# A change to a kernel

A Trainium2 kernel in Tile. Each change is traced through the code before it is run; then its result is given, and at the end why.

## The inputs

From the reference program:

~~~python
kernel_name = 'mk_gnn_preln_d2_gnn_r8_570a43'
~~~

The reference program's inputs, by name, type and shape:

~~~text
x: float32 [6250, 160]
src: int32 [100000]
dst: int32 [100000]
edge_attr_16: float32 [100000, 16]
edge_attr_4: float32 [100000, 4]
node_vec1: float32 [6250, 1]
L0_gnn_wm000: float32 [64, 1, 64]
L0_gnn_wm011: float32 [64, 1, 32]
L0_gnn_wm101: float32 [32, 1, 32]
L0_gnn_wm110: float32 [32, 1, 64]
L0_gnn_lm0: float32 [64, 64]
L0_gnn_lm1: float32 [32, 32]
L0_gnn_wu000: float32 [64, 64, 64]
L0_gnn_wu011: float32 [64, 32, 32]
L0_gnn_wu101: float32 [32, 64, 32]
L0_gnn_wu110: float32 [32, 32, 64]
L0_gnn_lu0: float32 [64, 64]
L0_gnn_lu1: float32 [32, 32]
L1_gnn_W_ss: float32 [64, 64]
L1_gnn_W_sv: float32 [64, 32]
L1_gnn_W_vs: float32 [32, 32]
L1_gnn_W_vv: float32 [32, 64]
L1_gnn_W_rad: float32 [160, 16]
L1_gnn_b_rad: float32 [160]
L1_gnn_L_s: float32 [64, 64]
L1_gnn_L_v: float32 [32, 32]
~~~

## The kernel

This version passes the check below. Parts that the changes do not touch are left out, as marked.

~~~python
import itertools
import math
from contextlib import ExitStack, nullcontext
import numpy as np
import concourse.bass as bass
import concourse.tile as tile
from concourse import mybir
from concourse.ap import dram_disjoint_views
from concourse.masks import make_identity
from concourse._compat import with_exitstack
F32 = mybir.dt.float32
I32 = mybir.dt.int32
# ... lines 13 to 15 left out
OP = mybir.AluOpType
PSUM = bass.MemoryType.PSUM
DRAM = bass.MemoryType.DRAM
P = 128
M0, M1 = 64, 32
V = 3 * M1
F = M0 + V
NT = 3
GB = 6
NTAB = 4
AHEAD = 3
WT = 12
BW = 25
# ... lines 29 to 35 stand in the diff
def pad_row(n):
    return n + P
@with_exitstack
def gnn_kernel(ctx: ExitStack, tc: tile.TileContext, a: dict, out: bass.AP):
    nc = tc.nc
    x = a["x"]
    N = x.shape[0]
    ET = a["src"].shape[1]
    E = ET * P
    T1W = F + M1 + 3 * M0
    oC1, oS1, oB1 = 0, M1, M1 + F
    ROWS = -(-(N + P + 1) // P) * P
# ... lines 48 to 55 stand in the diff
    agg = [dram.tile([ROWS, F], F32, name=f"wagg{j}") for j in range(2)]
    ident = const.tile([P, P], F32, name="ident")
    make_identity(nc, ident)
    zero = const.tile([P, 644], F32, name="zero")
    nc.gpsimd.memset(zero, 0.0)
    def weight(pool, name, scales=()):
        src = a[name]
        t = pool.tile(list(src.shape), F32, name="w_" + name)
        nc.scalar.dma_start(t, src)
        for lo, hi, s in scales:
            nc.vector.tensor_scalar_mul(t[:, lo:hi], t[:, lo:hi], s)
# ... lines 67 to 76 stand in the diff
        return t
    def iota(name, pattern, base, step, dtype=F32, pool=const):
        t = pool.tile([P] + [c for _, c in pattern], dtype, name=name)
        nc.gpsimd.iota(t, pattern=pattern, base=base, channel_multiplier=step,
                       allow_small_or_imprecise_dtypes=True)
# ... lines 82 to 88 stand in the diff
    nc.scalar.dma_start(pair_i, a["pairs"].to_broadcast([P, NP]))
    rel = const.tile([P, ET], F32, name="rel")
# ... lines 91 to 102 stand in the diff
        nc.vector.tensor_scalar_mul(r, src_f, 1.0 / BW)
        nc.vector.tensor_copy(q_i, r)
        nc.vector.tensor_copy(qb, q_i)
        nc.vector.scalar_tensor_tensor(r, qb, -float(BW), src_f, op0=OP.mult, op1=OP.add)
        nc.vector.tensor_single_scalar(r2, r, 0.0, op=OP.is_lt)
        nc.vector.tensor_sub(qb, qb, r2)
        nc.vector.tensor_single_scalar(r2, r, float(BW), op=OP.is_ge)
        nc.vector.tensor_add(qb, qb, r2)
        nc.vector.tensor_copy(q_i, qb)
        EP = -(-ET // 8) * 8
# ... lines 113 to 116 left out
        for j, (op, v) in enumerate(((OP.arith_shift_right, 4), (OP.bitwise_and, 15))):
            nc.vector.tensor_single_scalar(dig, q_i, v, op=op)
            nc.vector.tensor_copy(digb[:, :ET], dig)
            o = cp.tile([P, EP // 8, 16, 8], BF16, name="dig0") if j == 0 else \
                cp.tile([P, 16, EP // 8, 8], BF16, name="dig1")
# ... lines 122 to 131 left out
        nc.vector.tensor_reduce(same_t, ident.rearrange("p (h t) -> p t h", t=8), mybir.AxisListType.X, OP.add)
        same_h = cp.tile([P, 16], F32, name="same_h")
        nc.vector.tensor_reduce(same_h, idv, mybir.AxisListType.X, OP.add)
        cm = cp.tile([P, 16, 8], F32, name="cm")
# ... lines 136 to 142 stand in the diff
        cd = dram.tile([1, NBIN], F32, name="cd")
        nc.sync.dma_start(cd.rearrange("o (h l) -> (o h) l", h=16), cs)
        counts = cp.tile([P, NBIN], F32, name="counts")
        nc.sync.dma_start(counts, cd.to_broadcast([P, NBIN]))
# ... lines 147 to 149 left out
        nc.vector.tensor_tensor_scan(incl, counts, zb, 0.0, op0=OP.add, op1=OP.add)
        nc.vector.tensor_sub(start_f, incl, counts)
        nc.vector.tensor_copy(start_i, start_f[0:1])
        base_f = cp.tile([P, NW], F32, name="base_f")
# ... lines 154 to 166 stand in the diff
                                base_f[:, :ET // WT, None].to_broadcast([P, ET // WT, WT]), op=OP.subtract)
        if full < ET:
            nc.vector.tensor_scalar_sub(rel[:, full:], dst_f[:, full:], base_f[:, NW - 1:NW])
        nc.vector.tensor_tensor(r.rearrange("p (w t) -> p w t", t=WP), dst_f.rearrange("p (w t) -> p w t", t=WP),
# ... lines 171 to 177 stand in the diff
        nc.vector.tensor_sub(near[:, :NW - 2], base_f[:, 2:], base_f[:, :NW - 2])
        nc.vector.tensor_single_scalar(near[:, :NW - 2], near[:, :NW - 2], float(P), op=OP.is_lt)
        nc.vector.tensor_single_scalar(zb[:, :NB], counts[:, :NB], float(CAP), op=OP.is_gt)
        tot = cp.tile([P, 3], F32, name="tot")
        nc.vector.tensor_reduce(tot[:, 0:1], bad, mybir.AxisListType.X, OP.add)
        nc.vector.tensor_reduce(tot[:, 1:2], near[:, :NW - 2], mybir.AxisListType.X, OP.add)
# ... lines 184 to 224 stand in the diff
        w = flat.shape[1]
# ... lines 226 to 280 stand in the diff
            big = s.enter_context(tc.tile_pool(name="sb", bufs=2))
            pool = s.enter_context(tc.tile_pool(name="se", bufs=3))
            deep = s.enter_context(tc.tile_pool(name="sd", bufs=8))
            pc = s.enter_context(tc.tile_pool(name="spc", bufs=4, space=PSUM))
            pm = s.enter_context(tc.tile_pool(name="spm", bufs=2, space=PSUM))
# ... lines 286 to 305 left out
            G = 2 * WP
            CB = 4 * G
            blk = None
            for t0 in range(0, ET, G):
# ... lines 310 to 335 stand in the diff
                        j = t - t0
                        hot = deep.tile([P, NBIN], F16, name="hot")
                        nc.vector.tensor_scalar(hot, binb, qb[:, t:t + 1], None, op0=OP.is_equal)
                        rank = pc.tile([P, NBIN], F32, name="rank")
# ... lines 340 to 355 left out
    def update():
        with ExitStack() as s:
# ... lines 358 to 363 left out
            py = s.enter_context(tc.tile_pool(name="py", bufs=4, space=PSUM))
            pu = s.enter_context(tc.tile_pool(name="pu", bufs=1, space=PSUM))
            pt = s.enter_context(tc.tile_pool(name="pt", bufs=2, space=PSUM))
# ... lines 367 to 373 left out
            w1 = scaled("f1", f1)
            lu0 = scaled("flu0", c8)
            lu1 = scaled("lu1", c32)
            n0 = weight(wp, "fn0", [(0, 32, i3 * c8 * i2), (32, 96, c8 * i2)])
            n1 = weight(wp, "n1", [(0, 288, i3 * c32 * i2)])
            s1 = wp.tile([P, 28 + M1], F32, name="s1")
# ... lines 380 to 385 stand in the diff
            nc.gpsimd.iota(node, pattern=[[BW, 4], [1, 32]], base=0, channel_multiplier=0,
                           allow_small_or_imprecise_dtypes=True)
            nc.gpsimd.memset(node[:, :, BW:], -1.0)
            quad = wp.tile([P, 4, BW], F32, name="quad")
            nc.vector.tensor_copy(quad, ident.rearrange("p (b n) -> p b n", b=4)[:, :, 0:BW])
            def sums(r0, n, into):
                blocks = []
                for q in range(0, n // BW, 4):
# ... lines 394 to 396 left out
                    for b in range(nq):
                        with tc.issue_after(last[-1]) if last else nullcontext():
                            at = nc.sync.value_load(start_i[0:1, b0 + b:b0 + b + 1], min_val=0, max_val=E)
# ... lines 400 to 406 left out
                    p = pt.tile([P, 4 * P], F32, name="ptr")
# ... lines 408 to 411 left out
                    ag = pool.tile([P, 4, P], F32, name="ag", bufs=6)
# ... lines 413 to 421 left out
                for j in range(4):
                    p = pt.tile([P, 4 * P], F32, name="ptr")
                    for ag, c, nq in blocks:
                        nc.tensor.matmul(p[:, c:c + nq * BW], ag[:32 * nq, j],
                                         quad[:32 * nq, :nq].rearrange("p b n -> p (b n)"), start=True, stop=True)
                    t = two.tile([P, 4 * P], F32, name=f"a{j}")
                    nc.scalar.copy(t[:, :n], p[:, :n])
# ... lines 429 to 454 stand in the diff
                out1 = pu.tile([V, 4 * P], F32, name="out1")
                outs = (out0, out1)
                nc.tensor.matmul(out0[:M0, :n], lu0, x0[:, :n], start=True, stop=False)
                nc.tensor.matmul(out1[:, :n], lu1, x1[:, :n], start=True, stop=False)
                rounds = []
# ... lines 460 to 472 left out
                queue, xb = [], {}
                def second():
                    for pr, o, part, w in queue.pop(0):
                        k = o, part.start
                        left[k] -= 1
                        nc.tensor.matmul(outs[o][part, :n], w, pr[:, :n], start=k in fresh, stop=left[k] == 0)
                        fresh.discard(k)
                def times(one, other):
# ... lines 481 to 507 stand in the diff
                for _ in side:
                    pass
                u0 = pool.tile([P, 4 * P], F32, name="u0")
                u1 = pool.tile([V, 4 * P], F32, name="u1")
# ... lines 512 to 559 stand in the diff
    def windows():
        with ExitStack() as s:
# ... lines 562 to 564 left out
            once = s.enter_context(tc.tile_pool(name="wonce", bufs=1))
            pg = s.enter_context(tc.tile_pool(name="wpg", bufs=2, space=PSUM))
# ... lines 567 to 572 stand in the diff
                t0, nt = tiles[u]
                got[u] = gat.tile([P, NT, T1W], F32, name="wgot")
# ... lines 575 to 581 stand in the diff
            for u, (t0, nt) in enumerate(tiles):
                if u + AHEAD < len(tiles):
                    gather(u + AHEAD)
                w, first = t0 // WT, t0 % WT
# ... lines 586 to 591 left out
                q, half = t0 // GB, t0 % GB // NT
# ... lines 593 to 622 left out
                if t0 + nt - 1 == last:
                    o = pool.tile([P, F], F32, name="wo")
                    nc.scalar.copy(o, acc)
                    with tc.issue_after(wrote[-1]) if wrote else nullcontext():
                        row = nc.sync.value_load(base_i[0:1, w:w + 1], min_val=0, max_val=N - 1)
                    wrote.append(nc.sync.dma_start(agg[w % 2][bass.ds(row, P), :], o).ins)
    def last():
        with tc.tile_pool(name="fw", bufs=1) as wp, tc.tile_pool(name="f", bufs=3) as pool, \
# ... lines 631 to 653 stand in the diff
            keep = gs.enter_context(tc.tile_pool(name="gkeep", bufs=1))
            parts(const, keep)
    def parts(const, keep):
        T0W = 2 * F + M1 + 3 * M0
        T1W = F + M1 + 3 * M0
        oC0, oB0 = 2 * F, 2 * F + M1
        oC1, oB1 = F, F + M1
        NB = -(-N // P)
        NG = -(-NB // 4)
# ... lines 663 to 668 stand in the diff
        def weight(name, scales=()):
            src = a[name]
            t = const.tile(list(src.shape), F32, name="w_" + name)
            nc.scalar.dma_start(t, src)
            for lo, hi, s in scales:
                nc.vector.tensor_scalar_mul(t[:, lo:hi], t[:, lo:hi], s)
# ... lines 675 to 680 stand in the diff
            row = pwp.tile([P, P], F32, name="pwrow")
            for j in range(P):
# ... lines 683 to 687 left out
        groups = []
# ... lines 689 to 697 left out
        for tab, w in ((T0, T0W), (T1, T1W)):
# ... lines 699 to 701 left out
        with tc.tile_pool(name="a", bufs=2) as pool, tc.tile_pool(name="ap1", bufs=2, space=PSUM) as pt, \
                tc.tile_pool(name="ap2", bufs=2, space=PSUM) as pm:
            for g, r0, n, nb, rows in groups:
                xt = pool.tile([P, 4, F], F32, name="xt", bufs=3)
# ... lines 706 to 711 left out
                tt = pool.tile([P, 4, T0W], F32, name="tt")
                for b in range(nb):
                    c = slice(b * rows, (b + 1) * rows)
                    pp = pm.tile([P, 1024], F32, name="pp")
# ... lines 716 to 731 left out
                once = s.enter_context(tc.tile_pool(name="once", bufs=1))
# ... lines 733 to 763 left out
                        blocks[k] = ep.tile([GB * 16 + 1, CH, P], F32, name="blk")
# ... lines 765 to 809 left out
                    q = po.tile([P, NT, F + 1], F32, name="psum")
# ... lines 811 to 835 left out
            wp = s.enter_context(tc.tile_pool(name="wp", bufs=1))
# ... lines 837 to 839 left out
            py = s.enter_context(tc.tile_pool(name="py", bufs=4, space=PSUM))
            pu = s.enter_context(tc.tile_pool(name="pu", bufs=1, space=PSUM))
            pt = s.enter_context(tc.tile_pool(name="pt", bufs=2, space=PSUM))
# ... lines 843 to 857 left out
            pick = wp.tile([V, V, M1], F32, name="pick")
# ... lines 859 to 864 left out
            s0 = wp.tile([P, 62 + P], F32, name="s0")
# ... lines 866 to 887 left out
                    p = pt.tile([P, 4 * P], F32, name="ptr")
# ... lines 889 to 918 left out
                def second():
                    for pr, o, w in queue.pop(0):
                        left[o] -= 1
                        nc.tensor.matmul(outs[o][:, :cols], w, pr[:, :cols], start=False, stop=left[o] == 0)
# ... lines 923 to 937 left out
                u0 = pool.tile([M0, 4 * P], F32, name="u0")
                u1 = pool.tile([V, 4 * P], F32, name="u1")
# ... lines 940 to 942 left out
            def back(u0, u1, g, r0, n, nb, rows):
                h = hh[g]
                for b in range(nb):
                    c = slice(b * rows, (b + 1) * rows)
                    p = pt.tile([P, 4 * P], F32, name="ptr")
                    nc.tensor.transpose(p[:rows, 0:M0], u0[:, c], ident[:M0, :M0])
                    nc.tensor.transpose(p[:rows, M0:F], u1[:, c], ident[:V, :V])
                    nc.vector.tensor_add(xh[g][:rows, b], xh[g][:rows, b], p[:rows, 0:F])
                norm_relu(pool, xh[g], h, nb, rows)
                sT = transposed(pool, pt, h, nb, rows, 0, M0, "sT", "s")
                vT = transposed(pool, pt, h, nb, rows, M0, F, "vT", "s")
                tt = pool.tile([P, 4, T1W], F32, name="tt")
                for b in range(nb):
                    c = slice(b * rows, (b + 1) * rows)
                    p = pt.tile([P, 4 * P], F32, name="ptr")
                    for lo, lhs, w in ((0, sT, n0[:, 0:64]), (64, vT, n1[:, 0:96]),
                                       (160, sT, n0[:, 64:96]), (192, vT, n1[:, 96:288])):
                        nc.tensor.matmul(p[:rows, lo:lo + w.shape[1]], lhs[:, c], w, start=True, stop=True)
                    nc.scalar.copy(tt[:rows, b], p[:rows, :T1W])
                nc.sync.dma_start(rows_of(T1, r0, n, rows), tt[:rows, :nb])
# ... lines 963 to 970 left out
        ls = weight("ls", [(0, 64, c8)])
        lv = weight("lv", [(0, 96, c32)])
        edges(1)
        with tc.tile_pool(name="f", bufs=3) as pool, tc.tile_pool(name="fp1", bufs=2, space=PSUM) as pt, \
                tc.tile_pool(name="fp2", bufs=2, space=PSUM) as pm:
            for g, r0, n, nb, rows in groups:
# ... lines 977 to 980 left out
                sT = transposed(pool, pt, h, nb, rows, 0, M0, "sT", "s")
                vT = transposed(pool, pt, h, nb, rows, M0, F, "vT", "s")
                for b in range(nb):
                    c = slice(b * rows, (b + 1) * rows)
                    p = pm.tile([P, F], F32, name="pl")
                    nc.tensor.matmul(p[:rows, 0:M0], sT[:, c], ls, start=True, stop=True)
# ... lines 987 to 993 stand in the diff
        update()
        windows()
# ... lines 996 to 1074 left out
    back = np.empty_like(perm)
    back[perm] = np.arange(F)
    return np.ascontiguousarray(r.results[0]["out"][:, back])
~~~

## The check

Each version is built for the chip and then run in the instruction-level simulator with its race detector on. The run must end, and the outputs must be finite and agree with the reference within bounds. A version can fail by a data race, a semaphore race, a deadlock, NaN or inf, wrong values, a read of memory that it has not written, or a refusal by the build. The simulator fills memory that was never written with NaN and refuses most reads of bytes that still belong to an earlier tile. Tile gives a tile its slot at its first write; tiles of one tag take their slots in the order in which the code first writes them, while other ready work may be reordered; a deadlock over slots is found when the kernel is built. The race detector takes semaphore waits and drains, with what follows from them, as order. Queue order serves between TensorE's matmuls and transposes, except in the row-tile case below; on another engine it does not order a compute instruction's write after an earlier compute instruction's read, whatever the distance. It also counts as data races, when nothing orders them, two engines on one PSUM bank and 32-partition quadrant, reads included; two matmuls from different row tiles of one tiling mode into one bank and quadrant; and two Pool instructions in which different Q7 cores both read or both write the same 16 partitions, the cores being counted from each operand's start partition. A wait on an engine's compute instruction covers its earlier compute instructions. Most reads of SBUF or PSUM bytes last written under another tensor's name are refused, padding included.

## Change 1, to the kernel above

~~~diff
--- before.py
+++ after.py
@@ -29,7 +29,9 @@
 WP = 2
 NBIN = 256
 CAP = 512
-R = 125
+DW = 24
+GN = 500
+GP = 512
 NV = 16
 CW = 4
 EPS = 1e-5
@@ -48,8 +50,10 @@
     const = ctx.enter_context(tc.tile_pool(name="const", bufs=1))
     dram = ctx.enter_context(tc.tile_pool(name="dram", bufs=1, space=DRAM))
     T1 = dram.tile([ROWS, T1W], F32, name="T1")
-    T0 = dram.tile([N + BW, 5 * F], F32, name="T0s")
-    hT = dram.tile([F, N], F32, name="hT")
+    T0 = dram.tile([N + DW, 5 * F], F32, name="T0s")
+    NG = -(-N // GN)
+    hT = dram.tile([NG, F, GP], F32, name="hT")
+    hX = dram.tile([NG, 3, M0, GP], BF16, name="hX")
     xs = dram.tile([N, F], F32, name="xs")
     hs = dram.tile([N, F], F32, name="hs")
     msgs = dram.tile([E + CAP, F + 1], F32, name="msgs")
@@ -67,10 +71,10 @@
         return t
     i3, i2 = 1.0 / math.sqrt(3.0), 1.0 / math.sqrt(2.0)
     c96, c8, c32 = 1.0 / math.sqrt(96.0), 1.0 / 8.0, 1.0 / math.sqrt(32.0)
-    idx_i = {}
-    for n in ("dst", "src"):
-        idx_i[n] = const.tile([P, ET], I32, name=n + "_i")
-        nc.sync.dma_start(idx_i[n], a[n])
+    def index(pool, n):
+        t = pool.tile([P, ET], I32, name=n + "_i")
+        nc.sync.dma_start(t, a[n])
+        return t
     def edge_attr(pool):
         t = pool.tile([P, ET, 4], F32, name="attr")
         nc.sync.dma_start(t, a["attr4"])
@@ -82,7 +86,7 @@
         return t
     NW, NP = -(-ET // WT), -(-ET // WP)
     NB = N // BW
-    assert NB * BW == N and NB <= NBIN and ET % WP == 0
+    assert NB * BW == N and NB <= NBIN and ET % WP == 0 and GN % (4 * BW) == 0
     base_i = const.tile([P, NW], I32, name="base_i")
     nc.scalar.dma_start(base_i, a["heads"].to_broadcast([P, NW]))
     pair_i = const.tile([P, NP], I32, name="pair_i")
@@ -91,12 +95,13 @@
     lane = iota("lane", [[1, P]], 0, 0)
     fits_i = const.tile([1, 1], I32, name="fits_i")
     src_f = const.tile([P, ET], F32, name="src_f")
-    nc.vector.tensor_copy(src_f, idx_i["src"])
     qb = const.tile([P, ET], F32, name="qb")
     pairl = const.tile([P, NP], F32, name="pairl")
     start_f = const.tile([P, NBIN], F32, name="start_f")
     start_i = const.tile([1, NBIN], I32, name="start_i")
-    with tc.tile_pool(name="chk", bufs=1) as cp, tc.tile_pool(name="chkp", bufs=1, space=PSUM) as cpp:
+    def check(cp, cpp):
+        src_i, dst_i = index(cp, "src"), index(cp, "dst")
+        nc.vector.tensor_copy(src_f, src_i)
         q_i = cp.tile([P, ET], I32, name="q_i")
         r = cp.tile([P, ET], F32, name="r")
         r2 = cp.tile([P, ET], F32, name="r2")
@@ -136,7 +141,7 @@
         nc.vector.tensor_tensor(cm, cnt, same_t[:, None, :].to_broadcast([P, 16, 8]), op=OP.mult)
         cr = cp.tile([P, 16], F32, name="cr")
         nc.vector.tensor_reduce(cr, cm, mybir.AxisListType.X, OP.add)
-        cq = cpp.tile([16, 16], F32, name="cq")
+        cq = cpp.tile([16, 16], F32, name="cq", tag="small")
         nc.tensor.matmul(cq, same_h, cr, start=True, stop=True)
         cs = cp.tile([16, 16], F32, name="cs")
         nc.vector.tensor_copy(cs, cq)
@@ -154,13 +159,13 @@
         nc.vector.tensor_copy(base_f, base_i)
         pair_f = cp.tile([P, NP], F32, name="pair_f")
         nc.vector.tensor_copy(pair_f, pair_i)
-        five = iota("five", [[-5, BW - 1]], -5, 1, pool=cp)
+        five = iota("five", [[-5, DW - 1]], -5, 1, pool=cp)
         nc.vector.tensor_single_scalar(five, five, 0.0, op=OP.is_ge)
         node = cp.tile([P, 1], F32, name="node")
         nc.vector.tensor_reduce(node, five, mybir.AxisListType.X, OP.add)
         nc.vector.tensor_scalar_add(pairl, pair_f, node)
         dst_f = cp.tile([P, ET], F32, name="dst_f")
-        nc.vector.tensor_copy(dst_f, idx_i["dst"])
+        nc.vector.tensor_copy(dst_f, dst_i)
         full = ET // WT * WT
         nc.vector.tensor_tensor(rel[:, :full].rearrange("p (w t) -> p w t", t=WT),
                                 dst_f[:, :full].rearrange("p (w t) -> p w t", t=WT),
@@ -171,7 +176,7 @@
                                 pair_f[:, :, None].to_broadcast([P, NP, WP]), op=OP.subtract)
         bad = cp.tile([P, ET], F32, name="bad")
         nc.vector.tensor_single_scalar(bad, rel, 0.0, op=OP.is_lt)
-        for v, lim, op in ((rel, P - 1, OP.is_gt), (r, BW - 1, OP.is_gt), (r, 0, OP.is_lt)):
+        for v, lim, op in ((rel, P - 1, OP.is_gt), (r, DW - 1, OP.is_gt), (r, 0, OP.is_lt)):
             nc.vector.scalar_tensor_tensor(bad, v, float(lim), bad, op0=op, op1=OP.add)
         nc.vector.scalar_tensor_tensor(bad, dst_f, float(N), bad, op0=OP.is_lt, op1=OP.mult)
         near = cp.tile([P, NW], F32, name="near")
@@ -184,41 +189,41 @@
         nc.vector.tensor_reduce(tot[:, 2:3], zb[:, :NB], mybir.AxisListType.X, OP.add)
         one = cp.tile([P, 1], F32, name="one")
         nc.gpsimd.memset(one, 1.0)
-        fp = cpp.tile([1, 3], F32, name="fp")
+        fp = cpp.tile([1, 3], F32, name="fp", tag="small")
         nc.tensor.matmul(fp, one, tot, start=True, stop=True)
         fs = cp.tile([1, 1], F32, name="fs")
         nc.vector.tensor_reduce(fs, fp, mybir.AxisListType.X, OP.add)
         nc.vector.tensor_single_scalar(fits_i, fs, 0.0, op=OP.is_equal)
     def rows_of(t, r0, n, rows):
         return t[r0:r0 + n].rearrange("(b p) f -> p b f", p=rows)
-    def norm_relu(pool, xt, dst, nb, rows):
+    def norm_relu(pool, xt, dst, bl):
+        nb, most = len(bl), bl[0][1]
         mv = pool.tile([P, 4, 2], F32, name="mv")
         st = pool.tile([P, 4, 6], F32, name="st")
-        for b in range(nb):
+        if bl[-1][1] < most:
+            nc.gpsimd.memset(mv[:, nb - 1], 0.0)
+        for b, (_, rows) in enumerate(bl):
             nc.vector.bn_stats(st[:rows, b], xt[:rows, b])
             nc.vector.bn_aggr(mv[:rows, b], st[:rows, b])
         sd = pool.tile([P, 4], F32, name="sd")
-        nc.vector.tensor_scalar_add(sd[:rows, :nb], mv[:rows, :nb, 1], EPS)
-        nc.scalar.activation(sd[:rows, :nb], sd[:rows, :nb], AF.Sqrt)
+        nc.vector.tensor_scalar_add(sd[:most, :nb], mv[:most, :nb, 1], EPS)
+        nc.scalar.activation(sd[:most, :nb], sd[:most, :nb], AF.Sqrt)
         rs = pool.tile([P, 4], F32, name="rs")
-        nc.vector.reciprocal(rs[:rows, :nb], sd[:rows, :nb])
+        nc.vector.reciprocal(rs[:most, :nb], sd[:most, :nb])
         nm = pool.tile([P, 4], F32, name="nm")
-        nc.vector.scalar_tensor_tensor(nm[:rows, :nb], mv[:rows, :nb, 0], -1.0, rs[:rows, :nb],
+        nc.vector.scalar_tensor_tensor(nm[:most, :nb], mv[:most, :nb, 0], -1.0, rs[:most, :nb],
                                        op0=OP.mult, op1=OP.mult)
-        for b in range(nb):
+        for b, (_, rows) in enumerate(bl):
             nc.scalar.activation(dst[:rows, b], xt[:rows, b], AF.Relu,
                                  bias=nm[:rows, b:b + 1], scale=rs[:rows, b:b + 1])
-    def transposed(pool, psum, h, nb, rows, lo, hi, name, eng):
+    def transposed(pool, psum, h, bl, lo, hi, name):
         p = psum.tile([P, 4 * P], F32, name="ptr")
         w = hi - lo
-        for b in range(nb):
-            nc.tensor.transpose(p[:w, b * rows:(b + 1) * rows], h[:rows, b, lo:hi],
-                                ident[:rows, :rows])
+        for b, (c, rows) in enumerate(bl):
+            nc.tensor.transpose(p[:w, c:c + rows], h[:rows, b, lo:hi], ident[:rows, :rows])
         t = pool.tile([w, 4 * P], F32, name=name)
-        if eng == "v":
-            nc.vector.tensor_copy(t[:, :nb * rows], p[:w, :nb * rows])
-        else:
-            nc.scalar.copy(t[:, :nb * rows], p[:w, :nb * rows])
+        n = sum(bl[-1])
+        nc.scalar.copy(t[:, :n], p[:w, :n])
         return t
     def clear(tab):
         flat = tab.rearrange("(p r) f -> p (r f)", p=P)
@@ -226,55 +231,91 @@
         k = next(k for k in range(1, w) if w % k == 0 and w // k <= 640)
         nc.sync.dma_start(flat.rearrange("p (k c) -> p k c", k=k),
                           zero[:, None, :w // k].to_broadcast([P, k, w // k]))
-    groups = []
-    for r0 in range(0, N, 4 * R):
-        groups.append((r0, min(4 * R, N - r0), min(4 * R, N - r0) // R))
-    def tables():
+    def transfer(eng, tab, t, r0, n, store=False):
+        f = n // P
+        for lo, hi, rows in ((0, f, P), (f, f + 1, n - f * P)):
+            if hi > lo and rows:
+                d = rows_of(tab, r0 + lo * P, (hi - lo) * rows, rows)
+                if store:
+                    eng.dma_start(d, t[:rows, lo:hi])
+                else:
+                    eng.dma_start(t[:rows, lo:hi], d)
+    def blocks_of(n):
+        return [(c, min(P, n - c)) for c in range(0, n, P)]
+    groups = [(r0, min(GN, N - r0)) for r0 in range(0, N, GN)]
+    def tables(wp, pool, pt, pm):
         for lo in range(0, 5 * F, 400):
-            nc.scalar.dma_start(T0[N:N + BW, lo:lo + 400], zero[:BW, :400])
+            nc.scalar.dma_start(T0[N:N + DW, lo:lo + 400], zero[:DW, :400])
         for lo in range(N, ROWS, P):
             hi = min(lo + P, ROWS)
             nc.scalar.dma_start(T1[lo:hi, :], zero[:hi - lo, :T1W])
         nc.scalar.dma_start(msgs[E:E + CAP, :].rearrange("(p i) f -> p (i f)", p=P),
                             zero[:, :4 * (F + 1)])
-        with tc.tile_pool(name="aw", bufs=1) as wp, tc.tile_pool(name="a", bufs=2) as pool, \
-                tc.tile_pool(name="ap1", bufs=2, space=PSUM) as pt, \
-                tc.tile_pool(name="ap2", bufs=2, space=PSUM) as pm:
-            s0 = weight(wp, "fs0", [(0, 64, c8), (64, 160, c96)])
-            v0 = weight(wp, "fv0", [(0, 96, c32), (96, 192, c96), (192, 384, i3 * c96)])
-            stage = []
-            for i in range(2):
-                t = wp.tile([R, 22 * F + M0], F32, name=f"tt{i}")
-                nc.gpsimd.memset(t, 0.0)
-                stage.append(t)
-            for g, (r0, n, nb) in enumerate(groups):
-                xt = pool.tile([R, 4, F], F32, name="xt", bufs=3)
-                nc.sync.dma_start(xt[:, :nb], rows_of(x, r0, n, R))
-                h = pool.tile([R, 4, F], F32, name="h")
-                norm_relu(pool, xt, h, nb, R)
-                xo = pool.tile([R, 4, F], F32, name="xo")
-                nc.gpsimd.tensor_tensor(xo[:, :nb], xt[:, :nb], h[:, :nb], op=OP.add)
-                nc.sync.dma_start(rows_of(xs, r0, n, R), xo[:, :nb])
-                s = transposed(pool, pt, h, nb, R, 0, M0, "sT", "v")
-                v = transposed(pool, pt, h, nb, R, M0, F, "vT", "s")
-                nc.scalar.dma_start(hT[0:M0, r0:r0 + n], s[:, :n])
-                nc.scalar.dma_start(hT[M0:F, r0:r0 + n], v[:, :n])
-                tt = stage[g % 2]
-                tb = tt[:, :20 * F].rearrange("p (b j f) -> p b j f", b=4, j=5)
-                td = tt[:, 2 * F + M0:2 * F + M0 + 20 * F].rearrange("p (b c) -> p b c", b=4)
-                for b in range(nb):
-                    c = slice(b * R, (b + 1) * R)
-                    pp = pm.tile([P, 1024], F32, name="pp")
-                    nc.tensor.matmul(pp[:R, 0:160], s[:, c], s0, start=True, stop=True)
-                    nc.tensor.matmul(pp[:R, 512:896], v[:, c], v0, start=True, stop=True)
-                    nc.vector.tensor_copy(tb[:, b, 0:2, 0:M0], pp[:R, 0:128].rearrange("p (j f) -> p j f", j=2))
-                    nc.scalar.copy(tb[:, b, 0:2, M0:F], pp[:R, 512:704].rearrange("p (j f) -> p j f", j=2))
-                    nc.vector.tensor_copy(tb[:, b, 2:5, 0:M0], pp[:R, 704:896].rearrange("p (j f) -> p j f", j=3))
-                    nc.scalar.copy(td[:, b, 0:3 * 192].rearrange("p (k c) -> p k c", k=3)[:, :, 0:M1],
-                                   pp[:R, None, 128:160].to_broadcast([R, 3, M1]))
-                nc.sync.dma_start(rows_of(T0, r0, n, R), tt[:, :nb * 5 * F].rearrange("p (b c) -> p b c", b=nb))
-            for t in agg:
-                clear(t)
+        s0 = weight(wp, "fs0", [(0, 64, c8), (64, 160, c96)])
+        v0 = weight(wp, "fv0", [(0, 96, c32), (96, 192, c96), (192, 384, i3 * c96)])
+        stage = []
+        for i in range(3):
+            t = wp.tile([P, 22 * F + M0], F32, name=f"tt{i}")
+            nc.gpsimd.memset(t, 0.0)
+            stage.append(t)
+        starts = list(range(0, N, 4 * P))
+        xts = {}
+        def load(g):
+            xts[g] = pool.tile([P, 4, F], F32, name="xt", bufs=6)
+            transfer(nc.sync, x, xts[g], starts[g], min(4 * P, N - starts[g]))
+        for g in range(min(5, len(starts))):
+            load(g)
+        for g, r0 in enumerate(starts):
+            if g + 5 < len(starts):
+                load(g + 5)
+            n = min(4 * P, N - r0)
+            bl = blocks_of(n)
+            xt = xts.pop(g)
+            h = pool.tile([P, 4, F], F32, name="h")
+            norm_relu(pool, xt, h, bl)
+            xo = pool.tile([P, 4, F], F32, name="xo")
+            for b, (_, rows) in enumerate(bl):
+                nc.gpsimd.tensor_tensor(xo[:rows, b], xt[:rows, b], h[:rows, b], op=OP.add)
+            transfer(nc.gpsimd, xs, xo, r0, n, store=True)
+            ps = pt.tile([P, 4 * P], F32, name="ptr")
+            pv = pt.tile([P, 4 * P], F32, name="ptr")
+            for b, (c, rows) in enumerate(bl):
+                nc.tensor.transpose(ps[:M0, c:c + rows], h[:rows, b, 0:M0], ident[:rows, :rows])
+                nc.tensor.transpose(pv[:V, c:c + rows], h[:rows, b, M0:F], ident[:rows, :rows])
+            s = pool.tile([M0, 4 * P], F32, name="sT")
+            v = pool.tile([V, 4 * P], F32, name="vT")
+            nc.vector.tensor_copy(s[:, :n], ps[:M0, :n])
+            nc.scalar.copy(v[:, :n], pv[:V, :n])
+            parts = [pool.tile([M0, 4 * P], BF16, name=f"s{j}") for j in range(3)]
+            rest = pool.tile([M0, 4 * P], F32, name="rest")
+            nc.scalar.copy(parts[0][:, :n], ps[:M0, :n])
+            nc.gpsimd.tensor_tensor(rest[:, :n], s[:, :n], parts[0][:, :n], op=OP.subtract)
+            nc.gpsimd.tensor_copy(parts[1][:, :n], rest[:, :n])
+            nc.gpsimd.tensor_tensor(parts[2][:, :n], rest[:, :n], parts[1][:, :n], op=OP.subtract)
+            cut = min(-r0 % GN, n)
+            for lo, hi in ((0, cut), (cut, n)):
+                if hi > lo:
+                    q, c = divmod(r0 + lo, GN)
+                    nc.scalar.dma_start(hT[q, 0:M0, c:c + hi - lo], s[:, lo:hi])
+                    nc.scalar.dma_start(hT[q, M0:F, c:c + hi - lo], v[:, lo:hi])
+                    for j in range(3):
+                        nc.gpsimd.dma_start(hX[q, j, :, c:c + hi - lo], parts[j][:, lo:hi])
+            tt = stage[g % 3]
+            tb = tt[:, :20 * F].rearrange("p (b j f) -> p b j f", b=4, j=5)
+            td = tt[:, 2 * F + M0:2 * F + M0 + 20 * F].rearrange("p (b c) -> p b c", b=4)
+            for b, (c, rows) in enumerate(bl):
+                pp = pm.tile([P, 1024], F32, name="pp")
+                nc.tensor.matmul(pp[:rows, 0:160], s[:, c:c + rows], s0, start=True, stop=True)
+                nc.tensor.matmul(pp[:rows, 512:896], v[:, c:c + rows], v0, start=True, stop=True)
+                nc.vector.tensor_copy(tb[:rows, b, 0:2, 0:M0], pp[:rows, 0:128].rearrange("p (j f) -> p j f", j=2))
+                nc.scalar.copy(td[:rows, b, 0:3 * 192].rearrange("p (k c) -> p k c", k=3)[:, :, 0:M1],
+                               pp[:rows, None, 128:160].to_broadcast([rows, 3, M1]))
+                nc.vector.tensor_copy(tb[:rows, b, 2:5, 0:M0],
+                                      pp[:rows, 704:896].rearrange("p (j f) -> p j f", j=3))
+                nc.scalar.copy(tb[:rows, b, 0:2, M0:F], pp[:rows, 512:704].rearrange("p (j f) -> p j f", j=2))
+            transfer(nc.sync, T0, tt[:, :20 * F].rearrange("p (b c) -> p b c", b=4), r0, n, store=True)
+        for t in agg:
+            clear(t)
     def scatter():
         with ExitStack() as s:
             wp = s.enter_context(tc.tile_pool(name="sw", bufs=1))
@@ -310,26 +351,26 @@
                 nt = min(G, ET - t0)
                 if t0 % CB == 0:
                     nb = min(CB, ET - t0) * P
-                    dstb = big.tile([5 * BW, CB * P], I32, name="dstb")
-                    nc.sync.dma_start(dstb[:, :nb], a["dstrow"][0:1, t0 * P:t0 * P + nb].to_broadcast([5 * BW, nb]))
-                    attb = big.tile([5 * BW, CB * P], F32, name="attb")
+                    dstb = big.tile([5 * DW, CB * P], I32, name="dstb")
+                    nc.sync.dma_start(dstb[:, :nb], a["dstrow"][0:1, t0 * P:t0 * P + nb].to_broadcast([5 * DW, nb]))
+                    attb = big.tile([5 * DW, CB * P], F32, name="attb")
                     nc.sync.dma_start(attb[:, :nb], a["attr5"][None, :, t0 * P:t0 * P + nb]
-                                      .to_broadcast([BW, 5, nb]))
+                                      .to_broadcast([DW, 5, nb]))
                 pr = pm.tile([P, G, 256], F32, name="pmsg")
                 rec = pool.tile([P, G, F + 1], F32, name="rec")
                 pos = pool.tile([P, G], F32, name="pos")
                 for w in range(t0 // WP, (t0 + nt) // WP):
-                    tw = pool.tile([5 * BW, F], F32, name="tw", bufs=6)
+                    tw = pool.tile([5 * DW, F], F32, name="tw", bufs=6)
                     at = nc.sync.value_load(pair_i[0:1, w:w + 1], min_val=0, max_val=N - 1) \
                         if blk is None else None
                     if blk is not None:
                         with tc.issue_after(blk):
                             at = nc.sync.value_load(pair_i[0:1, w:w + 1], min_val=0, max_val=N - 1)
-                    blk = nc.sync.dma_start(tw, T0[bass.ds(at, BW), :].rearrange("n (j f) -> (n j) f", j=5)).ins
+                    blk = nc.sync.dma_start(tw, T0[bass.ds(at, DW), :].rearrange("n (j f) -> (n j) f", j=5)).ins
                     o = (w * WP % CB) * P
-                    d = pool.tile([5 * BW, WP, P], F32, name="d")
+                    d = pool.tile([5 * DW, WP, P], F32, name="d")
                     nc.vector.scalar_tensor_tensor(d.rearrange("p t e -> p (t e)"), dstb[:, o:o + WP * P],
-                                                   pairl[:5 * BW, w:w + 1], attb[:, o:o + WP * P],
+                                                   pairl[:5 * DW, w:w + 1], attb[:, o:o + WP * P],
                                                    op0=OP.is_equal, op1=OP.mult)
                     for i in range(WP):
                         t = w * WP + i
@@ -380,6 +421,10 @@
             nc.gpsimd.memset(s1, 0.0)
             for i in range(4):
                 nc.gpsimd.memset(s1[32 * i:32 * i + 32, 28 + i:29 + i], 1.0)
+            pick = wp.tile([V, M1, M0], BF16, name="pick")
+            for i in range(3):
+                c = slice(M1 * i, M1 * i + M1)
+                nc.vector.tensor_copy(pick[c], ident[c, c, None].to_broadcast([M1, M1, M0]))
             both = wp.tile([P, M0], F32, name="both")
             nc.vector.tensor_add(both, ident[:, 0:M0], ident[:, M0:P])
             node = wp.tile([P, 4, 32], F32, name="node")
@@ -429,26 +474,29 @@
                     outs.append(t)
                     yield
                 into.append(outs)
-            def loads(r0, n):
-                c = slice(r0, r0 + n)
+            def loads(g, n):
                 x0 = two.tile([M0, 4 * P], F32, name="x0")
-                nc.sync.dma_start(x0[:, :n], hT[0:M0, c])
+                nc.sync.dma_start(x0[:, :n], hT[g, 0:M0, :n])
                 x1 = two.tile([V, 4 * P], F32, name="x1")
-                nc.sync.dma_start(x1[:, :n], hT[M0:F, c])
+                nc.sync.dma_start(x1[:, :n], hT[g, M0:F, :n])
                 x1k = two.tile([P, 3, 4 * P], F32, name="x1k")
                 for i in range(4):
                     nc.sync.dma_start(x1k[M1 * i:M1 * i + M1, :, :n],
-                                      hT[M0:F, c].rearrange("(k v) n -> v k n", k=3))
-                return x0, x1, x1k
-            def rows(r0, n, lo, each, reps):
+                                      hT[g, M0:F, :n].rearrange("(k v) n -> v k n", k=3))
+                x3 = two.tile([V, 2, 4 * P], BF16, name="x3")
+                for i in range(3):
+                    nc.sync.dma_start(x3[M1 * i:M1 * i + M1, :, :n],
+                                      hX[g, i, :, :n].rearrange("(s u) n -> u s n", s=2))
+                return x0, x1, x1k, x3
+            def rows(g, n, lo):
                 t = wide.tile([P, CW, 4 * P], F32, name="xb")
-                for i in range(each):
-                    src = hT[lo:lo + CW * each, r0:r0 + n].rearrange("(c i) n -> i c n", i=each)
+                for i in range(4):
+                    src = hT[g, lo:lo + CW * 4, :n].rearrange("(c i) n -> i c n", i=4)
                     (nc.sync if i % 2 else nc.scalar).dma_start(
-                        t[reps * i:reps * i + reps, :, :n], src[i:i + 1].to_broadcast([reps, CW, n]))
+                        t[M1 * i:M1 * i + M1, :, :n], src[i:i + 1].to_broadcast([M1, CW, n]))
                 return t
-            def products(r0, n, sides, ag, side):
-                x0, x1, x1k = sides
+            def products(g, n, sides, ag, side):
+                x0, x1, x1k, x3 = sides
                 a0, a1k = ag[0], ag[1:]
                 halves = (slice(0, M0), slice(M0, P))
                 out0 = pu.tile([P, 4 * P], F32, name="out0")
@@ -481,27 +529,30 @@
                     pr = prod.tile([P, 4 * P], F32, name="pr")
                     nc.vector.tensor_tensor(pr[:, :n], one, other, op=OP.mult)
                     return pr
-                for r in rounds:
+                def first(w, rhs):
+                    y = py.tile([P, 4 * P], F32, name="y")
+                    nc.tensor.matmul(y[:, :n], w, rhs, start=True, stop=True)
+                    return y[:, :n]
+                for j, r in enumerate(rounds):
                     made = []
+                    c = r[0][1]
                     if r[0][0] == "y":
-                        c = r[0][1]
-                        ys = []
-                        for half, rhs in zip(halves, (x0, a0)):
-                            y = py.tile([P, 4 * P], F32, name="y")
-                            nc.tensor.matmul(y[:, :n], w1[half, c], rhs[half, :n], start=True, stop=True)
-                            ys.append(y)
+                        ys = [first(w1[half, c], rhs[half, :n]) for half, rhs in zip(halves, (x0, a0))]
                         for y, others in zip(ys, (a1k, [x1k[:, k] for k in range(3)])):
-                            for _, _, k, o, part, w in r:
-                                made.append((times(y[:, :n], others[k][:, :n]), o, part, w))
+                            made += [(times(y, others[k][:, :n]), o, part, w) for _, _, k, o, part, w in r]
+                    elif r[0][0] == "x":
+                        ys = [first(pick[:, (2 * e[1]) % M1:][:, :2].rearrange("p i v -> p (i v)"),
+                                    x3[:, 2 * e[1] // M1, :n]) for e in r]
+                        made = [(times(y, e[2][:, :n]),) + e[3:] for y, e in zip(ys, r)]
                     else:
-                        for kind, c, other, o, part, w in r:
-                            if c % CW == 0:
-                                xb[kind] = rows(r0, n, 2 * c, 2, M0) if kind == "x" else \
-                                    rows(r0, n, M0 + 4 * c, 4, M1)
-                            made.append((times(xb[kind][:, c % CW, :n], other[:, :n]), o, part, w))
+                        if c % CW == 0:
+                            xb = rows(g, n, M0 + 4 * c)
+                        made = [(times(xb[:, e[1] % CW, :n], e[2][:, :n]),) + e[3:] for e in r]
                     queue.append(made)
-                    if len(queue) > 1:
+                    if len(queue) > 3 or r[0][0] == "y" and len(queue) > 1:
                         second()
+                        if len(queue) > 1 and r[0][0] != "y":
+                            second()
                     next(side, None)
                 while queue:
                     second()
@@ -512,48 +563,47 @@
                 nc.scalar.copy(u0[:, :n], out0[:, :n])
                 nc.scalar.copy(u1[:, :n], out1[:, :n])
                 return u0, u1
-            def back(u0, u1, r0, n, nb):
-                xo = pool.tile([R, 4, F], F32, name="uxo")
-                nc.sync.dma_start(xo[:, :nb], rows_of(xs, r0, n, R))
-                for b in range(nb):
-                    c = slice(b * R, (b + 1) * R)
+            def back(u0, u1, r0, n):
+                bl = blocks_of(n)
+                xo = pool.tile([P, 4, F], F32, name="uxo")
+                transfer(nc.sync, xs, xo, r0, n)
+                for b, (c, rows) in enumerate(bl):
                     p = pt.tile([P, 4 * P], F32, name="ptr")
-                    nc.tensor.matmul(p[:R, 0:M0], u0[:, c], both, start=True, stop=True)
-                    nc.tensor.transpose(p[:R, M0:F], u1[:, c], ident[:V, :V])
-                    nc.vector.tensor_add(xo[:, b], xo[:, b], p[:R, 0:F])
+                    nc.tensor.matmul(p[:rows, 0:M0], u0[:, c:c + rows], both, start=True, stop=True)
+                    nc.tensor.transpose(p[:rows, M0:F], u1[:, c:c + rows], ident[:V, :V])
+                    nc.vector.tensor_add(xo[:rows, b], xo[:rows, b], p[:rows, 0:F])
                     yield
-                nc.sync.dma_start(rows_of(xs, r0, n, R), xo[:, :nb])
-                h = pool.tile([R, 4, F], F32, name="uh")
-                norm_relu(pool, xo, h, nb, R)
-                nc.sync.dma_start(rows_of(hs, r0, n, R), h[:, :nb])
+                transfer(nc.sync, xs, xo, r0, n, store=True)
+                h = pool.tile([P, 4, F], F32, name="uh")
+                norm_relu(pool, xo, h, bl)
+                transfer(nc.sync, hs, h, r0, n, store=True)
                 yield
-                sT = transposed(pool, pt, h, nb, R, 0, M0, "sT", "s")
+                sT = transposed(pool, pt, h, bl, 0, M0, "sT")
                 yield
-                vT = transposed(pool, pt, h, nb, R, M0, F, "vT", "s")
+                vT = transposed(pool, pt, h, bl, M0, F, "vT")
                 yield
-                tt = pool.tile([R, 4, T1W], F32, name="utt")
-                for b in range(nb):
-                    c = slice(b * R, (b + 1) * R)
+                tt = pool.tile([P, 4, T1W], F32, name="utt")
+                for b, (c, rows) in enumerate(bl):
                     p = pt.tile([P, 4 * P], F32, name="ptr")
-                    nc.tensor.matmul(p[:R, 0:96], sT[:, c], n0, start=True, stop=True)
-                    nc.tensor.matmul(p[:R, 96:384], vT[:, c], n1, start=True, stop=True)
-                    nc.scalar.copy(tt[:, b], p[:R, :T1W])
+                    nc.tensor.matmul(p[:rows, 0:96], sT[:, c:c + rows], n0, start=True, stop=True)
+                    nc.tensor.matmul(p[:rows, 96:384], vT[:, c:c + rows], n1, start=True, stop=True)
+                    nc.scalar.copy(tt[:rows, b], p[:rows, :T1W])
                     yield
-                nc.sync.dma_start(rows_of(T1, r0, n, R), tt[:, :nb])
+                transfer(nc.sync, T1, tt, r0, n, store=True)
             last = []
             into = []
-            for _ in sums(groups[0][0], groups[0][1], into):
+            for _ in sums(*groups[0], into):
                 pass
-            sides = loads(*groups[0][:2])
+            sides = loads(0, groups[0][1])
             rest = iter(())
-            for g, (r0, n, nb) in enumerate(groups):
+            for g, (r0, n) in enumerate(groups):
                 more = []
                 if g + 1 < len(groups):
-                    nxt = loads(*groups[g + 1][:2])
-                    more.append(sums(groups[g + 1][0], groups[g + 1][1], into))
-                u = products(r0, n, sides, into[g], itertools.chain(rest, *more))
+                    nxt = loads(g + 1, groups[g + 1][1])
+                    more.append(sums(*groups[g + 1], into))
+                u = products(g, n, sides, into[g], itertools.chain(rest, *more))
                 sides = nxt
-                rest = back(*u, r0, n, nb)
+                rest = back(*u, r0, n)
             for _ in rest:
                 pass
     tiles = [(t, min(NT, ET - t)) for t in range(0, ET, NT)]
@@ -567,6 +617,7 @@
             pa = s.enter_context(tc.tile_pool(name="wpa", bufs=2, space=PSUM))
             rad = weight(once, "rad")
             attr = edge_attr(once)
+            src_i = index(once, "src")
             CH = 22
             got, blocks = {}, {}
             def gather(u):
@@ -575,7 +626,7 @@
                 for i in range(nt):
                     nc.gpsimd.indirect_dma_start(
                         out=got[u][:, i], out_offset=None, in_=T1[:, :],
-                        in_offset=bass.IndirectOffsetOnAxis(ap=idx_i["src"][:, t0 + i:t0 + i + 1], axis=0))
+                        in_offset=bass.IndirectOffsetOnAxis(ap=src_i[:, t0 + i:t0 + i + 1], axis=0))
             for u in range(min(AHEAD, len(tiles))):
                 gather(u)
             acc, wrote = None, []
@@ -631,23 +682,25 @@
                 tc.tile_pool(name="fp1", bufs=2, space=PSUM) as pt, tc.tile_pool(name="fp2", bufs=2, space=PSUM) as pm:
             ls = weight(wp, "ls", [(0, 64, c8)])
             lv = weight(wp, "lv", [(0, 96, c32)])
-            for r0, n, nb in groups:
+            for r0 in range(0, N, 4 * P):
+                n = min(4 * P, N - r0)
+                bl = blocks_of(n)
                 ts = []
                 for j, src in enumerate((agg[0], agg[1], hs, xs)):
-                    t = pool.tile([R, 4, F], F32, name=f"fl{j}")
-                    (nc.sync if j % 2 else nc.scalar).dma_start(t[:, :nb], rows_of(src, r0, n, R))
-                    ts.append(t[:, :nb])
-                nc.vector.tensor_add(ts[0], ts[0], ts[1])
-                nc.vector.tensor_add(ts[0], ts[0], ts[2])
-                sT = transposed(pool, pt, ts[0], nb, R, 0, M0, "sT", "s")
-                vT = transposed(pool, pt, ts[0], nb, R, M0, F, "vT", "s")
-                for b in range(nb):
-                    c = slice(b * R, (b + 1) * R)
+                    t = pool.tile([P, 4, F], F32, name=f"fl{j}")
+                    transfer(nc.sync if j % 2 else nc.scalar, src, t, r0, n)
+                    ts.append(t)
+                for b, (c, rows) in enumerate(bl):
+                    nc.vector.tensor_add(ts[0][:rows, b], ts[0][:rows, b], ts[1][:rows, b])
+                    nc.vector.tensor_add(ts[0][:rows, b], ts[0][:rows, b], ts[2][:rows, b])
+                sT = transposed(pool, pt, ts[0], bl, 0, M0, "sT")
+                vT = transposed(pool, pt, ts[0], bl, M0, F, "vT")
+                for b, (c, rows) in enumerate(bl):
                     p = pm.tile([P, F], F32, name="pl")
-                    nc.tensor.matmul(p[:R, 0:M0], sT[:, c], ls, start=True, stop=True)
-                    nc.tensor.matmul(p[:R, M0:F], vT[:, c], lv, start=True, stop=True)
-                    nc.vector.tensor_add(ts[3][:, b], ts[3][:, b], p[:R])
-                nc.sync.dma_start(rows_of(out, r0, n, R), ts[3])
+                    nc.tensor.matmul(p[:rows, 0:M0], sT[:, c:c + rows], ls, start=True, stop=True)
+                    nc.tensor.matmul(p[:rows, M0:F], vT[:, c:c + rows], lv, start=True, stop=True)
+                    nc.vector.tensor_add(ts[3][:rows, b], ts[3][:rows, b], p[:rows])
+                transfer(nc.sync, out, ts[3], r0, n, store=True)
     def general():
         with ExitStack() as gs:
             const = gs.enter_context(tc.tile_pool(name="gconst", bufs=1))
@@ -663,6 +716,7 @@
         T0 = dram.tile([ROWS, T0W], F32, name="gT0")
         T1 = dram.tile([ROWS, T1W], F32, name="gT1")
         agg = [[dram.tile([ROWS, F], F32, name=f"agg{l}_{j}") for j in range(NTAB)] for l in range(2)]
+        idx_i = {k: index(const, k) for k in ("src", "dst")}
         rowno = const.tile([P, 1], F32, name="rowno")
         nc.gpsimd.iota(rowno, pattern=[[0, 1]], base=N, channel_multiplier=1,
                        allow_small_or_imprecise_dtypes=True)
@@ -675,6 +729,37 @@
             return t
         m0 = weight("m0", [(0, 64, c96), (64, 128, c8), (128, 160, c96)])
         m1 = weight("m1", [(0, 96, c96), (96, 192, c32), (192, 384, i3 * c96)])
+        def rows_of(t, r0, n, rows):
+            return t[r0:r0 + n].rearrange("(b p) f -> p b f", p=rows)
+        def norm_relu(pool, xt, dst, nb, rows):
+            mv = pool.tile([P, 4, 2], F32, name="mv")
+            st = pool.tile([P, 4, 6], F32, name="st")
+            for b in range(nb):
+                nc.vector.bn_stats(st[:rows, b], xt[:rows, b])
+                nc.vector.bn_aggr(mv[:rows, b], st[:rows, b])
+            sd = pool.tile([P, 4], F32, name="sd")
+            nc.vector.tensor_scalar_add(sd[:rows, :nb], mv[:rows, :nb, 1], EPS)
+            nc.scalar.activation(sd[:rows, :nb], sd[:rows, :nb], AF.Sqrt)
+            rs = pool.tile([P, 4], F32, name="rs")
+            nc.vector.reciprocal(rs[:rows, :nb], sd[:rows, :nb])
+            nm = pool.tile([P, 4], F32, name="nm")
+            nc.vector.scalar_tensor_tensor(nm[:rows, :nb], mv[:rows, :nb, 0], -1.0, rs[:rows, :nb],
+                                           op0=OP.mult, op1=OP.mult)
+            for b in range(nb):
+                nc.scalar.activation(dst[:rows, b], xt[:rows, b], AF.Relu,
+                                     bias=nm[:rows, b:b + 1], scale=rs[:rows, b:b + 1])
+        def transposed(pool, psum, h, nb, rows, lo, hi, name, eng):
+            p = psum.tile([P, 4 * P], F32, name="ptr")
+            w = hi - lo
+            for b in range(nb):
+                nc.tensor.transpose(p[:w, b * rows:(b + 1) * rows], h[:rows, b, lo:hi],
+                                    ident[:rows, :rows])
+            t = pool.tile([w, 4 * P], F32, name=name)
+            if eng == "v":
+                nc.vector.tensor_copy(t[:, :nb * rows], p[:w, :nb * rows])
+            else:
+                nc.scalar.copy(t[:, :nb * rows], p[:w, :nb * rows])
+            return t
         pw = const.tile([P, 1], F32, name="pw")
         pw25 = const.tile([P, 1], F32, name="pw25")
         with tc.tile_pool(name="pwp", bufs=1) as pwp:
@@ -987,7 +1072,11 @@
                     nc.tensor.matmul(p[:rows, M0:F], vT[:, c], lv, start=True, stop=True)
                     nc.vector.tensor_add(xh[g][:rows, b], xh[g][:rows, b], p[:rows])
                 nc.sync.dma_start(rows_of(out, r0, n, rows), xh[g][:rows])
-    tables()
+    with tc.tile_pool(name="aw", bufs=1) as wp, tc.tile_pool(name="a", bufs=2) as pool, \
+            tc.tile_pool(name="ap1", bufs=2, space=PSUM) as pt, tc.tile_pool(name="ap2", bufs=2, space=PSUM) as pm:
+        with tc.tile_pool(name="chk", bufs=1) as cp, tc.tile_pool(name="chkp", bufs=1, space=PSUM) as cpp:
+            check(cp, cpp)
+            tables(wp, pool, pt, pm)
     fits = nc.values_load(fits_i[0:1, 0:1], min_val=0, max_val=1)
     with tc.If(fits == 1) as branch:
         scatter()
~~~

### Trace

1. Hunks in order.
- Constants: `R` goes; `DW = 24`, `GN = 500`, `GP = 512` arrive.
- `T0` has `N + DW` rows; `hT` becomes `[NG, F, GP]`; new DRAM tile `hX` in BF16.
- `idx_i` becomes `index(pool, n)`; the assert gains `GN % 100 == 0`.
- `check(cp, cpp)` is a function; `cq` and `fp` share PSUM tag `small`; `five` and the limit on `r` use `DW`.
- `norm_relu` and `transposed` take block lists; a GpSimd memset of `mv` is new.
- `transfer`, `blocks_of`; `tables` walks 512 rows, splits `s` into three BF16 `parts`, stores cut at multiples of `GN`, reorders four copies out of `pp`.
- `scatter`: 120 partitions instead of 125.
- `update`: `pick`, `x3`, "x" rounds by matmul, `xb = rows(...)`, a deeper `queue`; `back` uses `blocks_of`.
- `windows` loads `src_i`; `last` walks 512 rows; `parts` gets private copies of the old helpers.
- `check` and `tables` run with pools `aw`, `a`, `ap1`, `ap2`, `chk`, `chkp` open together.

2. PSUM with all pools open. `ap1`: `ptr` is `[P, 512]` fp32, one bank, bufs 2, so 2 banks. `ap2`: `pp` is `[P, 1024]`, two banks, bufs 2, so 4 banks. `chkp`: `small` is one bank; `cnt` is allocated in lines left out. `cnt` is read as `[P, 16, 8]`, 128 columns, which fits one bank. The visible total is 8 of 8 if `cnt` takes one bank. `cq` is read by `tensor_copy(cs, cq)` before `fp` is written, and `tot` depends on `counts`, which comes from `cs`, so the single `small` slot frees in time.

3. SBUF. `aw`: three `tt` of 3584 × 4 = 14336 bytes, 43008, plus weights. `a`: `xt` 2560 × 6 = 15360; `h`, `xo` 5120 each; `sT`, `vT`, `rest` 4096 each; `parts` 6144. About 90 KiB before `chk` and `const`, which scale with `ET`. `ET` is not printed, and the total is not formed here.

4. Slots in `tables`. Trips 0 to 4 are loaded first; trip g loads g+5. Six `xt` tiles are live at most with `bufs=6`; `load(6)` at g = 1 takes the slot of `xt` 0, whose last reader is the `xo` add of trip 0. `ps` and `pv` hold both `ptr` slots and are released by copies that wait on nothing later. No cycle forms.

5. Does a short last block read unwritten rows? `sd[:most, :nb]` reads `mv[:most, nb-1]` while `bn_aggr` writes only `rows` rows. `nc.gpsimd.memset(mv[:, nb - 1], 0.0)` covers them, giving sqrt(EPS), finite. In `back`, n = 500 gives blocks 128, 128, 128, 116, and `transfer` moves `t[:128, 0:3]` and `t[:116, 3:4]`, exactly the rows written. `tt` is fully memset.

6. The cut. g = 0: `cut = 0`, the piece (0, 512) is stored with `q, c = 0, 0` into `hT[0, :, 0:512]`; `GP = 512` holds it, and columns 500 to 511 are surplus nodes. g = 1: r0 = 512, `cut = 488`; piece (0, 488) has `q, c = 1, 12`, columns 12 to 499. Who writes `hT[1, :, 0:12]`, nodes 500 to 511? Piece (0, 512) of g = 0 put them in `hT[0, :, 500:512]`, not in group 1. For g = 1 the second piece, (488, 512), starts at node 1000: `q, c = 2, 0`, 24 columns; g = 2 has r0 = 1024, `c = 24`, cut 476, which joins correctly. So the split works whenever `cut > 0` and fails when `r0 % GN == 0`, which holds at r0 = 0: `-0 % 500` is 0, and the 512-row trip crosses the boundary at 500 unsplit. `hT[1, :, 0:12]` and `hX[1, :, :, 0:12]` have no writer.

7. The readers. `nxt = loads(g + 1, groups[g + 1][1])` at g = 0 issues `nc.sync.dma_start(x0[:, :n], hT[g, 0:M0, :n])` with group 1, columns 0 to n, and the same for `x1`, `x1k`, `x3` from `hX[1]`; `rows` reads them too. More than one group is implied: `sides = nxt` needs `nxt` bound, and the prefetch is five trips deep. With N above 512 the twelve columns are unwritten DRAM, filled with NaN by the simulator. They pass into `matmul(out0[:M0, :n], lu0, x0[:, :n], ...)`, `u0`, `xo`, `xs` rows 500 to 511, `hs`, `T1`, and through `last` into `out`. This runs only under `fits == 1`; `DW = 24` tightens `r > DW - 1`, and whether the data still fits is not shown. On the `general` branch `hT` is unused.

8. PSUM readers in `tables`. `ps` is read by `nc.vector.tensor_copy(s...)` and `nc.scalar.copy(parts[0]..., ps[:M0, :n])`, two engines on one bank and quadrants 0–1. The Trainium skill, "PSUM — Partial Sum Buffer", states that reads against reads collide. Tile serializes same-bank pairs of two engines within one tensor, and `ps` is one tensor, so a wait is placed. The reordered `pp` copies are likewise pairs within one tile.

9. GpSimd chain. `rest`, `parts[1]`, `parts[2]` are SBUF operands starting at partition 0, so each core keeps its own 16 partitions. `gpsimd.dma_start(hX..., parts[j])` is BF16 to BF16. Three BF16 pieces rebuild `s` to about 24 bits.

10. `pick`. `ident[c, c, None].to_broadcast([32, 32, 64])` gives `pick[32i+u, u', :]` = 1 when u = u'. Starts 0, 32, 64 are quadrant starts. For `e[1] = c`, the stationary operand is `[96, 128]` with column (i, v) selecting u = 2c mod 32 + i; `x3[32j+u, s]` holds part j of feature 32s+u, with s = 2c // 32. The sum is feature 2c+i on partitions 64i to 64i+63, which matches the old `rows(..., 2 * c, 2, M0)`. Both operands are BF16, the output fp32; whether the builder objects to low precision lies outside the printed lines, and BF16 tiles already exist in `check`.

11. Rounds and queue. The construction of `rounds` and the bufs of `prod` and `wide` are left out, so the depth of `pr` against `len(queue) > 3` cannot be counted. `xb = rows(...)` binds in `products`, where `xb` was already assigned.

12. `scatter`: `five` counts k in 1..23 with p ≥ 5k, so `node = p // 5` up to 23 on 120 partitions, matching `(n j)` with `DW` rows; `at + 24` stays within `N + DW`. `general` reloads `idx_i` into its own `const` before use.

13. Weighing. The fault of steps 6 and 7 is certain on every schedule of the fast branch: `hT[1, :, 0:12]` and `hX[1, :, :, 0:12]` are read with no writer. Build refusals (steps 2, 3, 10, 11) would come earlier but no printed line shows one. The read is a DMA from DRAM never written, which the simulator fills with NaN; the first event is the read of unwritten memory, and NaN in twelve node rows follows from it. No earlier tile's bytes are shown at that address, and the fill would surface as NaN. The forecast is failure by NaN, with a reported unwritten read the near alternative, and a pass only if `fits` turns 0.

Verdict before the run: it produces NaN or inf (chance of passing: 9 in 100).

### Result

The version produced NaN or inf.

~~~text
NonfiniteError: hT_62 has 768 nan elements, 2.4%
~~~

## Trying a fix

Step 6 found it, and step 7 the reader. The 768 NaN elements are 64 rows by the 12 missing columns. The 2.4% is their share of `hT[1, 0:M0, :500]`, 32000 elements, so the message is the `x0` load. The repair must split the trip at node 500.

~~~diff
--- before.py
+++ after.py
@@ -293,5 +293,5 @@
             nc.gpsimd.tensor_copy(parts[1][:, :n], rest[:, :n])
             nc.gpsimd.tensor_tensor(parts[2][:, :n], rest[:, :n], parts[1][:, :n], op=OP.subtract)
-            cut = min(-r0 % GN, n)
+            cut = min(GN - r0 % GN, n)
             for lo, hi in ((0, cut), (cut, n)):
                 if hi > lo:
~~~

At `r0 = 0` the cut becomes 500, so (500, 512) goes to group 1, columns 0 to 11, in `hT` and `hX` alike. Other starts keep their cut. With `NB <= NBIN` there are at most 6400 nodes, so the remaining piece never reaches a second boundary. No tile grows. Two `hT` and three `hX` stores are added. The remaining risk is a fault that the NaN stop hid in the new rounds, `back` or `last`. Chance of passing: 85 in 100.

The patched version passed the check.

The pass confirms that the missing columns were the only fault the check met. The patched version was not run on a chip. The patch cures the fault: nodes 500 to 511 now reach group 1. It gives up nothing of the change, and at node 0 it stores two pieces instead of one. The loads in `update` are no place to mend, since they rightly expect the `n` nodes of group `g` in its columns 0 to `n` - 1.

## Why change 1 failed

The rule that decides the case comes from the code: a store must split at every multiple of `GN`, because `hT` and `hX` hold one group of `GN` nodes per first index. Before the change, `hT` was `[F, N]` and the store and the load used the same flat range `r0:r0 + n`, so no boundary between groups could be missed. The NaN fill is the simulator's.

A chip would be harmed too (not run): the code shows it reading whatever HBM held there as the features of nodes 500 to 511.

The trace in hindsight. Step 6 decided it, by taking the cut arithmetic at offset 0; step 7 named the reader.

The result settles the open doubts: the build accepted the PSUM total, the SBUF total, the BF16 `pick` matmul and the `pr` depth; `fits` was 1; the read surfaced as NaN, not as a refusal. The message comes at the read of `hT`, before anything reaches `out`. Steps 2, 3, 10 and 11 rested on left-out lines or the unprinted `ET`, and said so. The patched version differs from the failing one in the `cut` line alone, and its pass bears out the rest of the change under the check.

To carry over. When a producer and a consumer tile the same axis with different steps (here 512 and 500), run the split arithmetic at an offset that is an exact multiple of the consumer's step, offset 0 included, and list the writer of each column the consumer reads. Padding such as `GP` can absorb the unsplit piece without any bounds error.
